# A change to a kernel

A Trainium2 kernel in raw Bass. Each change is traced through the code before it is run; then its result is given, and at the end why.

## The inputs

From the reference program:

~~~python
kernel_name = 'mk_macaron_d4_jaxref_r8_44bd70'
~~~

The reference program's inputs, by name, type and shape:

~~~text
L0_attn_x: float32 [4, 1024, 128]
L0_attn_w_qkv: float32 [384, 128]
L0_attn_b_qkv: float32 [384]
L0_attn_w_out: float32 [128, 128]
L0_attn_b_out: float32 [128]
L0_ffn_w1_w: float32 [512, 128]
L0_ffn_w1_s: float32 [512]
L0_ffn_w2_w: float32 [512, 128]
L0_ffn_w2_s: float32 [512]
L0_ffn_h1_w: float32 [512, 512]
L0_ffn_h1_s: float32 [512]
L0_ffn_h2_w: float32 [512, 512]
L0_ffn_h2_s: float32 [512]
L0_ffn_w3_w: float32 [128, 512]
L0_ffn_w3_s: float32 [128]
L1_attn_in_proj_w: float32 [512, 128]
L1_attn_conv_w: float32 [256, 1, 4]
L1_attn_conv_b: float32 [256]
L1_attn_x_proj_w: float32 [32, 256]
L1_attn_dt_proj_w: float32 [256, 256]
L1_attn_dt_proj_b: float32 [256]
L1_attn_out_proj_w: float32 [128, 256]
L1_attn_A_log: float32 [16]
L1_attn_D_param: float32 [256]
L1_ffn_gate_w: float32 [8, 128]
L1_ffn_gate_b: float32 [8]
L1_ffn_w1: float32 [8, 128, 128]
L1_ffn_b1: float32 [8, 128]
L1_ffn_w2: float32 [8, 128, 128]
L1_ffn_b2: float32 [8, 128]
L1_ffn_w3: float32 [8, 128, 128]
L1_ffn_b3: float32 [8, 128]
L2_attn_in_proj_w: float32 [256, 128]
L2_attn_conv_w: float32 [128, 2]
L2_attn_conv_b: float32 [128]
L2_attn_x_proj_w: float32 [96, 128]
L2_attn_dt_proj_w: float32 [128, 64]
L2_attn_dt_proj_b: float32 [128]
L2_attn_A_log: float32 [128, 16]
L2_attn_Dp: float32 [128]
L2_attn_out_proj_w: float32 [128, 128]
L2_attn_mnorm_g: float32 [128]
L2_attn_mnorm_b: float32 [128]
L2_attn_n1_g: float32 [128]
L2_attn_n1_b: float32 [128]
L2_attn_n2_g: float32 [128]
L2_attn_n2_b: float32 [128]
L2_attn_n3_g: float32 [128]
L2_attn_n3_b: float32 [128]
L2_attn_ffn_w1: float32 [512, 128]
L2_attn_ffn_w2: float32 [128, 512]
L2_attn_fe_w: float32 [128, 128]
L2_attn_fe_b: float32 [128]
L2_ffn_router_w: float32 [128, 8]
L2_ffn_w1: float32 [8, 128, 128]
L2_ffn_w2: float32 [8, 128, 128]
L2_ffn_shared_gate_up: float32 [128, 256]
L2_ffn_shared_down: float32 [128, 128]
L2_ffn_shared_gate_w: float32 [128, 1]
L3_attn_Wq: float32 [128, 128]
L3_attn_Wk: float32 [128, 128]
L3_attn_Wv: float32 [128, 128]
L3_attn_Wp: float32 [128, 128]
L3_attn_bp: float32 [128]
L3_attn_conv_w: float32 [128, 3]
L3_attn_conv_b: float32 [128]
L3_ffn_Wr: float32 [8, 128]
L3_ffn_br: float32 [8]
L3_ffn_W1: float32 [8, 512, 128]
L3_ffn_b1: float32 [8, 512]
L3_ffn_W2: float32 [8, 128, 512]
L3_ffn_b2: float32 [8, 128]
L3_ffn_gamma: float32 [128]
L3_ffn_beta: float32 [128]
~~~

## The kernel

This version passes the check below. Parts that the changes do not touch are left out, as marked.

~~~python
import concourse.bass as bass
from concourse import mybir
from collections import namedtuple
P = 128
T = 4096
NB, S = 4, 1024
C = 512
NC_ = T // C
TILE = 128
TPC = C // TILE
NH, HD = 16, 8
E8 = 8
# ... lines 13 to 31 left out
N3 = {"q": 0, "k": 128, "v": 256, "p": 384}
# ... lines 33 to 75 left out
Norm = namedtuple("Norm", "at key src ready pair dst free gain bias pace centred twin", defaults=(1.0, False, None))
# ... lines 77 to 90 left out
    out, before = {}, {}
# ... lines 92 to 94 left out
        before[place] = release
# ... lines 96 to 98 left out
    out, before = {}, {}
# ... lines 100 to 102 left out
        before[place] = release
    return out
def build(nc, x_t, w0, w1, w2, w3, n0, n1, n2, n3, rw, cols, rows, mats, rope, zero, out):
# ... lines 106 to 178 left out
    w3n = at("attn3_weights", [P, N3_COLS], F32, nat + 4 * (N1_COLS + N2_COLS))
    assert place[0] <= 229344, place[0]
    psum = nc.alloc_psum_tensor("banks", [P, 8, C], F32)
# ... lines 182 to 200 left out
    def col(name, i=0):
        return colv[:, COLS[name] + i:COLS[name] + i + 1]
    def chunk(c):
        return X[:, c * C:(c + 1) * C]
    ident = matf[:, 0:P]
# ... lines 206 to 208 left out
        for half in range(2):
# ... lines 210 to 217 left out
        eng.matmul(o, wh, hi, start=first, stop=False)
        eng.matmul(o, wl, hi, start=False, stop=False)
        return eng.matmul(o, wh, lo, start=False, stop=last)
    on_pe, on_act, on_dve, on_pool, on_sp = [], [], [], [], []
    x_ready = [lambda c=c: (x_in[c], 16 if c < 2 else 32) for c in range(NC_)]
    norms, xn_uses = [], []
# ... lines 224 to 233 left out
    def sp_setup(eng):
        yield 0.0
        eng.dma_start(chunk(0), x_t[:, 0:C]).then_inc(x_in[0], 16)
        eng.dma_start(matf[:, :], mats[:, 0:KEPT_MATS]).then_inc(s.mats_in, 16)
        eng.dma_start(colv[:, :], cols).then_inc(s.mats_in, 16)
        eng.dma_start(chunk(1), x_t[:, C:2 * C]).then_inc(x_in[1], 16)
# ... lines 240 to 242 left out
        for half in range(2):
# ... lines 244 to 246 left out
        for c in range(2, NC_):
            yield 16.0 + 8 * (c // 2)
            eng.dma_start(chunk(c), x_t[:, c * C:(c + 1) * C]).then_inc(x_in[c], 16)
# ... lines 250 to 258 left out
        eng.tensor_tensor(tanh_cols[:, 0:4], colv[:, COLS["s1"]:COLS["s1"] + 4], halves[:, :],
                          ALU.mult).then_inc(s.const_ready)
# ... lines 261 to 294 left out
        out, before = [], {}
# ... lines 296 to 305 left out
    def pe_norm_in(eng):
        for n, (m, (b, free)) in enumerate(zip(norms, norm_banks())):
# ... lines 308 to 316 left out
            for t in range(TPC):
                sl = slice(t * TILE, (t + 1) * TILE)
# ... lines 319 to 349 left out
    def dve_norm_flat(eng):
        for n, (m, (b, _)) in enumerate(zip(norms, norm_banks())):
# ... lines 352 to 358 left out
            for t in range(TPC):
                sl = slice(t * TILE, (t + 1) * TILE)
# ... lines 361 to 363 left out
    def act_norm_rows(eng):
        for n, (m, (b, _)) in enumerate(zip(norms, norm_banks())):
# ... lines 366 to 372 left out
            if m.twin:
                eng.wait_ge(*m.twin())
                for t in range(TPC):
                    sl = slice(t * TILE, (t + 1) * TILE)
                    eng.activation(flat_once[:, sl], psum[:, b, sl], ACT.Copy, scale=rstd[:, k, 1, t:t + 1])
            for t in range(TPC):
                sl, r = slice(t * TILE, (t + 1) * TILE), t + TPC if m.twin else t
                z = eng.activation(flat[:, k, sl], psum[:, b, sl], ACT.Copy, scale=rstd[:, k, 1, r:r + 1])
            z.then_inc(s.norm_rows)
    def pe_norm_back(eng):
        for n, (m, (b, _)) in enumerate(zip(norms, norm_banks())):
            yield m.at + 6.6 * m.pace
            eng.wait_ge(*norm_scaled(n))
            for t in range(TPC):
                sl = slice(t * TILE, (t + 1) * TILE)
# ... lines 388 to 433 left out
        for k, (when, before, dst, src) in enumerate(staged):
# ... lines 435 to 441 left out
        for k, (when, before, dst, src) in enumerate(staged):
# ... lines 443 to 481 left out
        begin = ffn_b[i] - (28.0 if i else 25.0) if i % NC_ == 0 else ffn_b[i] - FFN_US - 16.0
        norms.append(Norm(begin, key, lambda: chunk(c), x_ready[c], lambda: (s.ffn_gt, 4 * i + 4), None, None, None, None))
        x_ready[c] = lambda: (s.ffn_done, i + 1)
# ... lines 485 to 566 left out
        for i, begin in enumerate(ffn_b):
# ... lines 568 to 591 left out
    def act_ffn_hidden(eng):
        for i, begin in enumerate(ffn_b):
            for o in range(8):
# ... lines 595 to 599 left out
                if j == 64:
                    eng.wait_ge(s.found_out0, 64 * NB)
                    eng.wait_ge(s.found_out1, 64 * NB)
# ... lines 603 to 607 left out
        for i, begin in enumerate(ffn_b):
# ... lines 609 to 628 left out
    def dve_ffn_last(eng):
        for i in range(len(ffn_b)):
            yield ffn_last_at(i) + 3.0
            xs = chunk(i % NC_)
# ... lines 633 to 647 left out
    for half in range(2):
        for i in range(TPC * (half + 1)):
            q0 = max(0, i * TILE - half * C)
# ... lines 651 to 655 left out
    STEPS = [(*step[:6], GROUP_US * step[6] / us_, GROUP_US * step[7] / us_) for step in STEPS]
# ... lines 657 to 670 left out
    SEARCH = [(i, 0, 2, 0, (i + 1) * TILE) for i in range(2)] + \
# ... lines 672 to 688 left out
        begin = group_at[4 * b]
        for half in range(2):
# ... lines 691 to 726 left out
    def sp_attn_setup(eng):
        yield 60.0
        eng.dma_start(rope_t[:, :, :], rope).then_inc(s.at_in, 16)
        eng.dma_start(w0n[:, :], n0).then_inc(s.at_in, 16)
# ... lines 731 to 745 left out
    def pe_ring(eng):
        for n, (when, key) in enumerate(items):
# ... lines 748 to 750 left out
            elif ring_slot[n]:
# ... lines 752 to 763 left out
            elif kind == "v":
# ... lines 765 to 768 left out
            elif kind == "search":
# ... lines 770 to 772 left out
                i, j0, per, k0, k1 = SEARCH[m]
                diag, width = k1 == (i + 1) * TILE, k1 - k0
                for j in range(per):
                    for side in range(2):
                        h = 2 * (j0 + j) + side
                        z = eng.matmul(ring_bank(n, side)[:, j * width:(j + 1) * width], q_of(g, h, i * TILE, (i + 1) * TILE),
                                       k_of(g, h, k0, k1), start=True, stop=not diag, tile_position=(64 * side, 0))
# ... lines 780 to 782 left out
            elif kind == "turn":
                g = key[1]
                eng.wait_ge(s.at_top, g + 1)
                z = eng.matmul(bank[0:32, 0:TILE], gr_t[:, 0, 256 * (g % 2):256 * (g % 2) + 32], ident, start=True, stop=True)
# ... lines 787 to 791 left out
    def dve_ring(eng):
        for n, (when, key) in enumerate(items):
# ... lines 794 to 797 left out
            if kind == "proj":
# ... lines 799 to 802 left out
                for table in range(2):
                    z = eng.scalar_tensor_tensor(out=turned(t, table), in0=ring_bank(n, table),
                                                 scalar=col(("bq", "bqs", "bk", "bks")[2 * side + table]),
                                                 in1=rope_t[:, table, half * C:half * C + C], op0=ALU.add, op1=ALU.mult)
                z.then_inc(s.ring_free)
            elif kind == "v":
# ... lines 809 to 814 left out
                for t in range(TPC):
                    v = eng.tensor_tensor(rows_v[:, t, :, 0:HD],
                                          bank[:, t * TILE:(t + 1) * TILE].rearrange("p (h c) -> p h c", c=HD),
                                          rowv[:, ROWS["bv"]:ROWS["bv"] + P].rearrange("p (h c) -> p h c", c=HD), ALU.add)
                v.then_inc(s.ring_free)
            elif kind == "search":
                _, g, m = key
                i, j0, per, k0, k1 = SEARCH[m]
                if m == 0 and g >= 2:
                    eng.wait_ge(s.shift_out, 16 * (g - 1))
                b0 = 1 + 2 * ring_slot[n]
                o = best_of(g)[:, :, i] if k0 == 0 else rest_of(g)[:, :, i - 4]
                eng.tensor_reduce(o.rearrange("p (n s) -> p s n", s=2)[:, :, j0:j0 + per],
                                  psum[:, b0:b0 + 2, 0:per * (k1 - k0)].rearrange("p s (n c) -> p s n c", n=per), AX.X,
# ... lines 829 to 832 left out
            elif kind == "turn":
                eng.tensor_scalar(low_of(key[1]), bank[0:32, 0:TILE], -1.0, None, ALU.mult).then_inc(s.ring_free)
            else:
                xs = chunk(2 * key[1] + key[2])
                eng.scalar_tensor_tensor(out=xs, in0=bank, scalar=col("bo"), in1=xs, op0=ALU.add,
                                         op1=ALU.add).then_inc(s.ring_free)
    def turns():
        for b in range(NB):
# ... lines 841 to 843 left out
    def pool_turned(eng):
        for t, b, half, side, when in turns():
            t0, t1 = turned(t, 0), turned(t, 1)
            yield when + 3.4
            eng.wait_ge(s.ring_free, ring_no["proj", b, half, side] + 1)
            eng.tensor_tensor(t0, t0, t1, ALU.add).then_inc(s.at_full)
            yield when + 6.0
            eng.wait_ge(s.at_hi, t + 1)
            eng.tensor_tensor(t1, t0, parts_t[:, t % 2, 0, :], ALU.subtract).then_inc(s.at_rest)
            yield when + 9.0
            eng.wait_ge(s.at_mid, t + 1)
            eng.tensor_tensor(parts_t[:, t % 2, 2, :], t1, parts_t[:, t % 2, 1, :], ALU.subtract).then_inc(s.at_parts)
    def act_turned(eng):
        for t, b, half, side, when in turns():
# ... lines 858 to 866 left out
        for t, b, half, side, when in turns():
# ... lines 868 to 872 left out
    def sp_stacks(eng):
        for g in range(GROUPS):
# ... lines 875 to 882 left out
            for h in range(2):
                for side, order in ((0, Q_PART), (1, K_PART)):
                    for n, part in enumerate(order):
                        at_ = 64 * h + HD * n
                        src = parts_d[b, side, part].rearrange("(j h d) t -> h d j t", h=2, d=HD)[h, :, 2 * (g % 4):2 * (g % 4) + 2]
                        dst = qs_t[at_:at_ + HD, k, :, :] if side == 0 else ks_t[at_:at_ + HD, k, h:4:2, :]
# ... lines 889 to 905 left out
    def units():
        for g in range(GROUPS):
            for n, (half, i, q0, diag, u0, count, _, _) in enumerate(STEPS):
# ... lines 909 to 921 left out
        bank = min(score_used, key=score_used.get)
# ... lines 923 to 932 left out
    def pe_scores(eng):
        for u, g, when, n, of in units():
            half, i, q0, diag = STEPS[n][:4]
            width = C - q0
# ... lines 937 to 941 left out
            elif score_at[u] == 0:
                eng.wait_ge(*normed(("at", NC_ - 1)))
            elif score_at[u] in (3, 4):
# ... lines 945 to 948 left out
            bank, cols_ = psum[:, score_at[u], :], slice(half * C + q0, half * C + C)
# ... lines 950 to 958 left out
    def act_exp(eng):
        for u, g, when, n, of in units():
# ... lines 961 to 969 left out
            eng.activation(weight_tile(u)[:, 0:width], psum[:, score_at[u], 0:width], ACT.Exp,
                           scale=HD ** -0.5).then_inc(s.at_exp)
    diag_units = [u0 + k for half, i, q0, diag, u0, count, _, _ in STEPS if diag for k in range(count)]
# ... lines 973 to 983 left out
    def pe_rows(eng):
        for g in range(GROUPS):
            for n, (half, i, q0, diag, u0, count, _, _) in enumerate(STEPS):
# ... lines 987 to 998 left out
                per, width = 4 // count, C - q0
                for k in range(4):
                    c9 = 9 * (4 * (g % 4) + k)
                    y = eng.matmul(psum[32 * k:32 * k + 32, 7, q0:C], v_of(g // 4)[:, i, c9:c9 + 32],
# ... lines 1003 to 1005 left out
    def act_found(eng):
        for g in range(GROUPS):
            for half in range(2):
# ... lines 1009 to 1012 left out
                elif g == 0 and half == 0:
                    eng.wait_ge(s.ffn_w3, NC_)
                eng.activation(found(g % 4, half), psum[:, 7, :], ACT.Copy).then_inc(s.at_acc)
    def sp_found(eng):
        for g in range(GROUPS):
            for half in range(2):
# ... lines 1019 to 1027 left out
                eng.dma_start(den_t, found_d[b, half, :, HD, :].rearrange("h (j c) -> h j c", c=64)).then_inc(s.den_in, 16)
# ... lines 1029 to 1032 left out
                eng.dma_start(num_t, found_d[b, half, :, 0:HD, :]).then_inc(s.num_in, 16)
# ... lines 1034 to 1038 left out
                eng.dma_start(recs_t, rec_d[b, half][:, None, :].broadcast_to([NH, HD, C])).then_inc(s.rec_in, 16)
    def halves_of_batches():
        for b in range(NB):
# ... lines 1042 to 1066 left out
    for c in range(NC_):
        x_ready[c] = lambda c=c: (s.ring_free, ring_no["out", c // 2, c % 2] + 1)
# ... lines 1069 to 1090 left out
    def pe_bias(eng):
# ... lines 1092 to 1094 left out
        for e in range(E8):
            z = eng.matmul(psum[:, 1, e:e + 1], w1k[:, e, :], col("l1b2", e), start=True, stop=True)
# ... lines 1097 to 1099 left out
        eng.matmul(psum[0:E8, 1, P:2 * P], bias1[:, 0, :], ident, start=True, stop=True).then_inc(s.bias_turn)
# ... lines 1101 to 1112 left out
    def sp_native(eng):
# ... lines 1114 to 1116 left out
        eng.dma_start(w1n[:, :], n1).then_inc(s.nat_in, 16)
        eng.dma_start(w2n[:, :], n2).then_inc(s.nat_in, 16)
        eng.dma_start(w3n[:, :], n3).then_inc(s.nat_in, 16)
# ... lines 1120 to 1153 left out
    def pe_gates(eng):
        base = 0
        for n, (when, kind, key) in enumerate(gated):
# ... lines 1157 to 1168 left out
            for t in range(TPC):
                sl, o0 = slice(t * TILE, (t + 1) * TILE), 2 * ne * t
                eng.matmul(psum[:, gate_bank(n), o0:o0 + 2 * ne], hi[:, sl], routerr[:, w:w + 2 * ne], start=True, stop=False)
                z = eng.matmul(psum[:, gate_bank(n), o0:o0 + ne + ne % 2], lo[:, sl], routerr[:, w:w + ne + ne % 2], start=False, stop=True)
# ... lines 1173 to 1176 left out
            eng.matmul(psum[0:TPC * ne, gate_bank(n), 0:TILE], gate_out_tile(n, kind), ident, start=True, stop=True).then_inc(s.gate_turn)
# ... lines 1178 to 1195 left out
    def dve_gates(eng):
        step, pows = 0, 0
        for n, (when, kind, key) in enumerate(gated):
# ... lines 1199 to 1279 left out
            elif kind == "l2":
# ... lines 1281 to 1350 left out
    def plan_moe(key, kind, c, begin, xp_release, keep=None, pace=1.0):
        at_ = begin - 22.0 - NORM_US * pace
        norms.append(Norm(at_, key, lambda: chunk(c), x_ready[c], xp_release, None, None, None, None, pace))
# ... lines 1354 to 1365 left out
    def plan_moe1(begin):
        for c in range(NC_):
# ... lines 1368 to 1374 left out
            x_ready[c] = lambda cc=cc: (s.m1_done, cc + 1)
    def m1_items(after):
        for cc, begin in enumerate(m1_at):
# ... lines 1378 to 1380 left out
        for cc, begin in enumerate(m1_at):
# ... lines 1382 to 1404 left out
    def act_m1_first(eng):
        for k, cc, e, when in m1_items(1.2):
# ... lines 1407 to 1413 left out
            eng.activation(p1_of(k)[0], psum[:, 2 + k % 2, :], ACT.Relu, bias=col("l1b1", e))
            eng.activation(h1_of(k), psum[:, 2 + k % 2, :], ACT.Relu, bias=col("l1b1", e)).then_inc(s.m1_h1)
# ... lines 1416 to 1459 left out
    def dve_m1_x(eng):
        for cc, begin in enumerate(m1_at):
            yield begin + M1_US * (E8 - 1) + 11.0
            xs = chunk(cc % NC_)
            eng.wait_ge(s.m1_z3, E8 * (cc + 1))
            eng.tensor_tensor(xs, psum[:, 6, :], xs, ALU.add).then_inc(s.m1_done)
# ... lines 1466 to 1470 left out
    ACROSS = (0, 2, 4, 6, 1, 3, 5, 7)
# ... lines 1472 to 1474 left out
    def numbered(names):
        return {name: n + 1 for n, name in enumerate(names.split())}
    MA_PE = numbered("in0 in1 gate0 gate1 dt0 dt1 bc bs bg out")
    MA_ACT = numbered("tail0 tail1 silu0 sz0 silu1 sz1 abs0 abs1 exp0 exp1 ln0 ln1 bt g")
    MA_DVE = numbered("conv0 conv1 m0 m1 m0a dt0 m1a dt1 ct gm y0a y0 y1a y1 x")
# ... lines 1480 to 1485 left out
    for i, c in enumerate(ACROSS):
        norms.append(Norm(ma_at[i] - 15.0, ("ma", i), lambda c=c: chunk(c), x_ready[c], None, None, None, None, None, 1.25))
        xn_uses.append((ma_at[i] - 15.0, ("ma", i), lambda i=i: ma_pe(i, "gate1")))
        x_ready[c] = lambda i=i: ma_dve(i, "x")
    def ma_tile(i, name):
        return wa_t[:, 8 * (i % MA_LANES) + ("xc0", "xc1", "sz0", "sz1", "a0", "m0", "a1", "m1").index(name), :]
# ... lines 1492 to 1497 left out
    for bank, uses in MA_BANKS.items():
# ... lines 1499 to 1501 left out
        before = ma_bank[i, name][1]
# ... lines 1503 to 1516 left out
    def act_ma_front(eng, chunks):
        for i in chunks:
# ... lines 1519 to 1523 left out
            for blk in range(2):
# ... lines 1525 to 1527 left out
                eng.activation(t, t, ACT.Silu, bias=col("m1cb", blk)).then_inc(ma_act(i, f"silu{blk}")[0])
# ... lines 1529 to 1533 left out
    def dve_ma_conv(eng, chunks):
        for i in chunks:
            count = 6 * i
            c = ACROSS[i]
            for blk in range(2):
# ... lines 1539 to 1545 left out
                eng.tensor_scalar(t, v, col("m1conv", 6 + blk), None, ALU.mult).then_inc(s.ma_conv)
                count += 1
                for d in range(1, 4):
                    w = col("m1conv", 2 * (3 - d) + blk)
# ... lines 1550 to 1562 left out
    def pe_ma_back(eng, chunks):
        for i in chunks:
# ... lines 1565 to 1589 left out
            eng.matmul(psum[:, 3, :], ones[0:16, :], ma_tile(i, "a1")[0:16, :], start=True, stop=True).then_inc(ma_pe(i, "bg")[0])
# ... lines 1591 to 1597 left out
    def act_ma_back(eng, chunks):
        for i in chunks:
            a0, a1 = ma_tile(i, "a0"), ma_tile(i, "a1")
            yield ma_at[i] + 16.0
            eng.wait_ge(*ma_pe(i, "dt0"))
            eng.activation(a0, psum[:, 4, :], ACT.Abs, bias=col("m1dtb", 0)).then_inc(ma_act(i, "abs0")[0])
            yield ma_at[i] + 18.2
            eng.wait_ge(*ma_pe(i, "dt1"))
            eng.activation(a1, psum[:, 5, :], ACT.Abs, bias=col("m1dtb", 1)).then_inc(ma_act(i, "abs1")[0])
            for o, a in enumerate((a0, a1)):
# ... lines 1608 to 1610 left out
            for o, a in enumerate((a0, a1)):
# ... lines 1612 to 1617 left out
            eng.activation(a0[0:16, :], psum[0:16, 6, :], ACT.Copy).then_inc(ma_act(i, "bt")[0])
            yield ma_at[i] + 37.2
            eng.wait_ge(*ma_pe(i, "bg"))
            eng.activation(a0, psum[:, 3, :], ACT.Copy).then_inc(ma_act(i, "g")[0])
    def dve_ma_back(eng, chunks):
        for i in chunks:
            a, m = (ma_tile(i, "a0"), ma_tile(i, "a1")), (ma_tile(i, "m0"), ma_tile(i, "m1"))
            xc, sz = (ma_tile(i, "xc0"), ma_tile(i, "xc1")), (ma_tile(i, "sz0"), ma_tile(i, "sz1"))
            for o in range(2):
                yield ma_at[i] + 17.5 + 2.3 * o
                eng.wait_ge(*ma_act(i, f"abs{o}"))
                eng.tensor_scalar(m[o], psum[:, 4 + o, :], col("m1dtb", o), 0.0, ALU.add, ALU.max).then_inc(ma_dve(i, f"m{o}")[0])
# ... lines 1630 to 1644 left out
            for k in range(2):
                yield ma_at[i] + 40.3 + 2.2 * k
                eng.wait_ge(*ma_dve(i, "gm"))
                eng.scalar_tensor_tensor(out=xc[k], in0=xc[k], scalar=col("m1D", k), in1=g, op0=ALU.mult,
# ... lines 1649 to 1653 left out
            xs = chunk(ACROSS[i])
            eng.wait_ge(*ma_pe(i, "out"))
            eng.tensor_tensor(xs, psum[:, 5, :], xs, ALU.add).then_inc(ma_dve(i, "x")[0])
# ... lines 1657 to 1664 left out
    def plan_moe2(begin):
        for c in range(NC_):
# ... lines 1667 to 1669 left out
            for e in range(9):
                u = 9 * cc + e
                assert len(spread) == m2_u(u)
                spread.append((m2_at[cc] + M2_US * e + (2.6 if e < 8 else 4.6), ("m2", cc), e, (s.m2_z2, u + 1)))
            x_ready[c] = lambda cc=cc: (s.m2_done, cc + 1)
    def m2_items(after, shared=0.0):
        for cc, begin in enumerate(m2_at):
            for e in range(9):
                yield 9 * cc + e, cc, e, begin + M2_US * e + after + (shared if e == 8 else 0.0)
    def pe_m2_first(eng):
        for k, cc, e, when in m2_items(0.0):
# ... lines 1681 to 1688 left out
            elif k == 72:
                eng.wait_ge(s.m2_h, 72)
                eng.wait_ge(*mb_dve(7, "yd"))
            elif k == 73:
                eng.wait_ge(s.m2_up, 8)
                eng.wait_ge(s.st_h, NS * NC_)
            elif e == 1:
                eng.wait_ge(s.m2_up, cc)
            elif e == 0:
# ... lines 1698 to 1741 left out
    def pe_m2_second(eng):
        for k, cc, e, when in m2_items(5.0, 1.0):
# ... lines 1744 to 1749 left out
            eng.matmul(psum[:, m2_acc(cc)[0], :], w2k[:, e, :], gt_of(m2_u(k)), start=e == 0, stop=e == 8).then_inc(s.m2_z2)
    def dve_m2_x(eng):
        for cc, begin in enumerate(m2_at):
            yield begin + M2_US * 8 + 7.6
            xs = chunk(cc % NC_)
            eng.wait_ge(s.m2_z2, 9 * (cc + 1))
            eng.tensor_tensor(xs, psum[:, m2_acc(cc)[0], :], xs, ALU.add).then_inc(s.m2_done)
# ... lines 1757 to 1765 left out
    MB_PE = numbered("s x z d bc dt out f0 f1 f2 f3 g fe")
    MB_ACT = numbered("sc tail cv silu sz d cr b0 abs m b1 exp ln b2 oc h0 h1 h2 h3")
    MB_DVE = numbered("conv r0 r1 dl u yd addf fb")
# ... lines 1769 to 1802 left out
    MISC = (("s", 12.0, "act", "sc"), ("x", 16.0, "dve", "conv"), ("z", 17.5, "act", "sz"), ("d", 25.0, "act", "d"),
            ("bc", 28.5, "dve", "r0"), ("dt", 30.5, "act", "m"), ("out", 99.7, "act", "oc"), ("f0", 139.0, "act", "h0"),
# ... lines 1805 to 1808 left out
        for name, after, who, step in MISC:
# ... lines 1810 to 1816 left out
    for i, c in enumerate(ACROSS):
        t0 = mb_at[i]
        norms.append(Norm(t0, ("h", i), lambda c=c: chunk(c), x_ready[c], None, None, None, col("n1g"), col("n1b"), PACE, True,
                          (lambda i=i: mb_pe(i - 1, "s")) if i else (lambda: (s.m1_z2, 128))))
        xn_uses.append((t0, ("h", i), lambda i=i: mb_pe(i, "z")))
        norms.append(Norm(t0 + 106.0, ("m", i), lambda i=i: sz_of(i), lambda i=i: mb_act(i, "oc"), None, None, None,
                          col("mg"), col("mb"), PACE, True))
        xn_uses.append((t0 + 106.0, ("m", i), lambda i=i: (s.mb_addm, i + 1)))
        norms.append(Norm(t0 + 124.0, ("f", i), lambda i=i: src_of(i), lambda i=i: (s.mb_addm, i + 1), None, None, None,
                          col("n2g"), col("n2b"), PACE, True))
        xn_uses.append((t0 + 124.0, ("f", i), lambda i=i: mb_pe(i, "g")))
        norms.append(Norm(t0 + 163.0, ("e", i), lambda i=i: src_of(i), lambda i=i: mb_dve(i, "addf"), None, None, None,
                          col("n3g"), col("n3b"), PACE, True))
        xn_uses.append((t0 + 163.0, ("e", i), lambda i=i: mb_pe(i, "fe")))
        x_ready[c] = lambda i=i: (s.mb_x, i + 1)
    def pe_mb(eng, chunks):
        for i in chunks:
            for name, after, _, _ in MISC:
# ... lines 1835 to 1841 left out
                if name == "s":
                    eng.wait_ge(*norm_scaled(norm_no["h", i]))
                    for t in range(TPC):
                        sl = slice(t * TILE, (t + 1) * TILE)
                        z = eng.transpose(bank[:, sl], flat_once[:, sl], ident)
                elif name == "x":
                    eng.wait_ge(*normed(("h", i)))
                    z = eng.matmul(bank, w2n[:, 0:P], xn(("h", i)), start=True, stop=True)
                elif name == "z":
                    z = eng.matmul(bank, w2n[:, P:2 * P], xn(("h", i)), start=True, stop=True)
                elif name == "d":
                    eng.wait_ge(*mb_act(i, "silu"))
                    z = eng.matmul(bank[0:64, :], w2n[:, N2["xdt"]:N2["xdt"] + 64], xc_of(i), start=True, stop=True)
                elif name == "bc":
                    z = eng.matmul(bank[0:96, :], w2n[:, N2["xbc"]:N2["xbc"] + 96], xc_of(i), start=True, stop=True)
                elif name == "dt":
                    eng.wait_ge(*mb_act(i, "d"))
                    z = eng.matmul(bank, w2n[0:64, N2["dt"]:N2["dt"] + P], d64, start=True, stop=True)
                elif name == "out":
                    eng.wait_ge(s.mb_yz, i + 1)
                    z = eng.matmul(bank, w2n[:, N2["o"]:N2["o"] + P], xc_of(i), start=True, stop=True)
                elif name == "g":
# ... lines 1864 to 1868 left out
                elif name == "fe":
# ... lines 1870 to 1877 left out
    def act_mb(eng, chunks):
        for i in chunks:
# ... lines 1880 to 1893 left out
            eng.activation(xc_of(i), misc_bank(i, "x"), ACT.Copy, scale=col("m2conv", 1)).then_inc(sem)
            yield t0 + 22.5
            eng.wait_ge(*mb_dve(i, "conv"))
            eng.activation(xc_of(i), xc_of(i), ACT.Silu, bias=col("m2cb")).then_inc(sem)
# ... lines 1898 to 1916 left out
            eng.activation(u_of(i), misc_bank(i, "dt"), ACT.Abs, bias=col("m2dtb")).then_inc(sem)
            if i >= 2:
                eng.wait_ge(s.st_da, NS * (i - 1))
            eng.activation(dl_of(i), misc_bank(i, "dt"), ACT.Relu, bias=col("m2dtb")).then_inc(sem)
            yield t0 + 36.0
            eng.wait_ge(*mb_dve(i, "r0"))
# ... lines 1923 to 1931 left out
            eng.wait_ge(*mb_dve(i, "r1"))
# ... lines 1933 to 1942 left out
    def dve_mb(eng, chunks):
        for i in chunks:
# ... lines 1945 to 1949 left out
            taken = eng.scalar_tensor_tensor(out=xc[:, 1:C], in0=v[:, 0:C - 1], scalar=col("m2conv", 0), in1=xc[:, 1:C],
                                             op0=ALU.mult, op1=ALU.add)
            if c % 2:
                eng.wait_ge(*mb_act(ACROSS.index(c - 1), "tail"))
                taken = eng.scalar_tensor_tensor(out=xc[:, 0:1], in0=tails[:, c - 1, 0, 3:4], scalar=col("m2conv", 0),
# ... lines 1955 to 1957 left out
            eng.wait_ge(*mb_act(i, "b0"))
            if i:
                eng.wait_ge(*mb_act(i - 1, "b2"))
            eng.tensor_tensor(rest_t[0:96, :], misc_bank(i, "bc")[0:96, :], bcb[0:96, :], ALU.subtract).then_inc(sem)
            yield t0 + 38.5
            eng.wait_ge(*mb_act(i, "b1"))
# ... lines 1964 to 1972 left out
            eng.scalar_tensor_tensor(out=xc, in0=xc, scalar=col("m2D"), in1=psum[:, 2, :], op0=ALU.mult,
# ... lines 1974 to 1979 left out
            eng.scalar_tensor_tensor(out=src, in0=misc_bank(i, "fe"), scalar=col("feb"), in1=src, op0=ALU.add,
                                     op1=ALU.add).then_inc(sem)
    def pool_mb(eng, chunks):
        for i in chunks:
# ... lines 1984 to 1992 left out
            eng.tensor_tensor(chunk(c), chunk(c), src, ALU.add).then_inc(s.mb_x)
# ... lines 1994 to 2010 left out
    def pe_state_zb(eng):
        for q, i, n, when in state_items(-3.2):
# ... lines 2013 to 2015 left out
            elif q == 1:
                eng.wait_ge(s.gate_step, M2_FIRST_GATES)
            elif q == 2:
# ... lines 2019 to 2021 left out
            if n == 0:
                eng.wait_ge(*mb_act(i, "b2"))
# ... lines 2024 to 2073 left out
    def pe_state_sum(eng):
        for q, i, n, when in state_items(6.8):
# ... lines 2076 to 2084 left out
            eng.matmul(psum[:, 2, :], ident, cc_of(q), start=n == 1, stop=n == NS - 1).then_inc(s.st_acc)
    def pe_fold(eng):
# ... lines 2087 to 2089 left out
        for o in range(4):
            w = N2["f1"] + o * P
            z = eng.transpose(psum[:, 6, o * P:(o + 1) * P], w2n[:, w:w + P], ident)
# ... lines 2093 to 2119 left out
    def plan_moe3(begin):
        for c in range(NC_):
            cc = len(m3_at)
            t0 = begin + M3_CHUNK * c
            m3_at.append(t0)
            plan_moe(("m3", cc), "l3", c, t0, lambda cc=cc: (s.m3_z1, 4 * E8 * (cc + 1)), lambda cc=cc: (s.m3_done, cc + 1))
            for e in range(E8):
                assert len(spread) == m3_u(E8 * cc + e)
                u = E8 * cc + e
                spread.append((t0 + 4 * M3_US * (e + 1) + 5.1, ("m3", cc), e, (s.moe_add, u + 1)))
            norms.append(Norm(t0 + 54.0, ("y", cc), lambda cc=cc: xn(("m3", cc)),
                              lambda cc=cc: (s.moe_add, E8 * (cc + 1)), None, lambda cc=cc: xn(("m3", cc)), None,
                              col("l3g"), col("l3be")))
            x_ready[c] = lambda cc=cc: (s.m3_done, cc + 1)
    def m3_blocks(after):
        for cc, begin in enumerate(m3_at):
# ... lines 2136 to 2143 left out
    def pe_m3_first(eng):
        for j, cc, e, f, when in m3_blocks(0.0):
# ... lines 2146 to 2152 left out
            elif j == 1:
# ... lines 2154 to 2156 left out
            if j == 256:
                eng.wait_ge(*la_dve(3, "kp1"))
            if j == 257:
                eng.wait_ge(*la_act(3, "vc1"))
            hi, lo = pair_of(("m3", cc))
            split_mm(eng, psum[:, 2 + j % 2, :], parts(w3r[:, e, :, :], f * P), hi, lo, True, True).then_inc(s.m3_z1)
    def act_m3(eng):
        for j, cc, e, f, when in m3_blocks(1.2):
# ... lines 2165 to 2168 left out
            else:
                eng.wait_ge(s.m2_z2, 144)
            if j >= 4:
                eng.wait_ge(s.m3_lo, j - 3)
            bias = col("l3b1", 4 * e + f)
# ... lines 2174 to 2181 left out
    def pe_m3_second(eng):
        for j, cc, e, f, when in m3_blocks(4.2):
# ... lines 2184 to 2187 left out
            elif f == 0 and k == 1:
                eng.wait_ge(s.m2_done, 15)
            elif f == 0:
                eng.wait_ge(s.moe_wt, k - 1)
            if k in (64, 65) and f == 0:
                eng.wait_ge(*la_dve(3, "dm1" if k == 64 else "x1"))
# ... lines 2194 to 2196 left out
    def dve_m3_weighed(eng):
        for j, cc, e, f, when in m3_blocks(5.1):
            if f == 3:
# ... lines 2200 to 2202 left out
                eng.wait_ge(s.m3_z2, j + 1)
                eng.wait_ge(*gate_ready(u))
                eng.scalar_tensor_tensor(out=gt_of(u), in0=psum[:, 4 + k % 2, :], scalar=col("l3b2", e), in1=gt_of(u),
                                         op0=ALU.add, op1=ALU.mult).then_inc(s.moe_wt)
    def pool_m3_add(eng):
        for j, cc, e, f, when in m3_blocks(6.1):
            if f == 3:
                k, total = j // 4, xn(("m3", cc))
                yield when
                eng.wait_ge(s.moe_wt, k + 1)
                if k:
                    eng.wait_ge(s.moe_add, k)
                eng.tensor_tensor(total, total, gt_of(m3_u(k)), ALU.add).then_inc(s.moe_add)
    def dve_m3_x(eng):
        for cc, begin in enumerate(m3_at):
            yield begin + 54.0 + NORM_US
            xs = chunk(cc % NC_)
            eng.wait_ge(*normed(("y", cc)))
            eng.scalar_tensor_tensor(out=xs, in0=xn(("m3", cc)), scalar=0.5, in1=xs, op0=ALU.mult,
                                     op1=ALU.add).then_inc(s.m3_done)
    on_pe += [pe_m3_first, pe_m3_second]
    on_act += [act_m3]
# ... lines 2225 to 2236 stand in the diff
        return (s.la_act0, s.la_act1)[b % 2], len(LA_ACT) * (b // 2) + LA_ACT[name]
    def la_dve(b, name):
        return (s.la_dve0, s.la_dve1)[b % 2], len(LA_DVE) * (b // 2) + LA_DVE[name]
    def la_tile(b, name):
        if name[0] == "q":
            return nat_t[:, 2 * (b % 2) + int(name[1]), :]
        return wb_t[:, 9 * (b % 2) + ("x0", "x1", "k0", "k1", "l0", "l1").index(name), :]
    LA_V = P + 4
    la_wide = [wb_t[:, 9 * k + 6:9 * k + 9, :].rearrange("p n c -> p (n c)") for k in range(2)]
    def la_values(b, t):
        return la_wide[b % 2][:, LA_V * t:LA_V * t + P + 1]
    def la_state(b, c0, c1):
        return la_wide[b % 2][:, LA_V * 8 + c0:LA_V * 8 + c1]
    def la_rec(b, half):
# ... lines 2251 to 2263 stand in the diff
        eng.wait_ge(s.m2_done, 16)
        for k in range(2):
            eng.memset(la_wide[k][:, 0:LA_V * 8], 1.0).then_inc(s.la_ones)
    def pe_la(eng, batches):
        for b in batches:
            t0 = la_at[b]
            for half in range(2):
                x, k = la_tile(b, f"x{half}"), la_tile(b, f"k{half}")
                begin = t0 + 6.8 * half
                yield begin
                eng.wait_ge(*normed(("la", 2 * b + half)))
                if half:
                    eng.wait_ge(*la_dve(b, "kp0"))
                elif b:
                    eng.wait_ge(*la_dve(b - 1, "kp1"))
                else:
                    eng.wait_ge(s.m3_h, 256)
                for t in range(TPC):
                    z = eng.matmul(psum[:, 2, t * TILE:(t + 1) * TILE], x[:, t * TILE:(t + 1) * TILE],
                                   w3n[:, N3["k"]:N3["k"] + P], start=True, stop=True)
                z.then_inc(la_pe(b, "k0")[0])
                yield begin + 1.2
# ... lines 2286 to 2292 stand in the diff
                z.then_inc(la_pe(b, "v0")[0])
                yield begin + 2.4
                if half:
                    eng.wait_ge(*la_dve(b, "qp0"))
                elif b:
                    eng.wait_ge(*la_dve(b - 1, "qp1"))
                eng.matmul(psum[:, 6, :], w3n[:, N3["q"]:N3["q"] + P], x, start=True, stop=True).then_inc(la_pe(b, "q0")[0])
                yield begin + 5.2
                eng.wait_ge(*la_dve(b, f"kp{half}"))
                eng.wait_ge(*la_act(b, f"vc{half}"))
                if half == 0:
                    if b:
                        eng.wait_ge(*la_dve(b - 1, "dm1"))
                    else:
                        eng.wait_ge(s.moe_wt, 64)
                        eng.wait_ge(s.la_ones, 2)
                for t in range(TPC):
                    z = eng.matmul(psum[:, 4, 0:P + 1], k[:, t * TILE:(t + 1) * TILE], la_values(b, TPC * half + t),
# ... lines 2311 to 2339 stand in the diff
            for half in range(2):
                begin = la_at[b] + 6.8 * half
                done = la_act(b, "c0")[0]
                for n, name in enumerate("kq"):
                    tile, bank = la_tile(b, f"{name}{half}"), psum[:, (2, 6)[n], :]
                    yield begin + (1.3, 3.6)[n]
                    eng.wait_ge(*la_pe(b, f"{name}{half}"))
                    eng.activation(tile, bank, ACT.Relu, scale=-1.0).then_inc(done)
                    yield begin + (2.0, 4.3)[n]
                    eng.wait_ge(*la_act(b, f"{name}r{half}"))
                    eng.activation(tile, tile, ACT.Exp, scale=-1.0).then_inc(done)
                    if n == 0:
                        yield begin + 2.7
                        eng.wait_ge(*la_pe(b, f"v{half}"))
                        if half == 0 and b < 2:
                            eng.wait_ge(s.la_ones, 2)
                        to = la_wide[b % 2][:, LA_V * TPC * half:LA_V * TPC * (half + 1)].rearrange("p (t c) -> p t c", c=LA_V)
                        eng.activation(to[:, :, 0:P], psum[:, 3, :].rearrange("p (t c) -> p t c", c=P), ACT.Copy).then_inc(done)
                yield begin + 5.0
                eng.activation(la_tile(b, f"l{half}"), la_tile(b, f"x{half}"), ACT.Identity, scale=col("c3w", 1),
                               bias=col("c3b")).then_inc(done)
    def dve_la(eng, batches):
        for b in batches:
            done = la_dve(b, "x0")[0]
            for half in range(2):
                x, loc, other = la_tile(b, f"x{half}"), la_tile(b, f"l{half}"), la_tile(b, f"x{1 - half}")
                begin = la_at[b] + 6.8 * half
                for n, name in enumerate("kq"):
                    tile, bank = la_tile(b, f"{name}{half}"), psum[:, (2, 6)[n], :]
                    yield begin + (2.9, 5.1)[n]
                    eng.wait_ge(*la_act(b, f"{name}e{half}"))
                    eng.scalar_tensor_tensor(out=tile, in0=bank, scalar=0.0, in1=tile, op0=ALU.max, op1=ALU.add).then_inc(done)
                n = "ab"[half]
                yield begin + 5.9
                eng.wait_ge(*la_act(b, f"c{half}"))
                eng.wait_ge(*normed(("la", 2 * b + 1)))
                eng.scalar_tensor_tensor(out=loc[:, 1:C], in0=x[:, 0:C - 1], scalar=col("c3w", 0), in1=loc[:, 1:C],
                                         op0=ALU.mult, op1=ALU.add).then_inc(done)
                eng.wait_ge(*la_dve(b, n + "0"))
                eng.scalar_tensor_tensor(out=loc[:, 0:C - 1], in0=x[:, 1:C], scalar=col("c3w", 2), in1=loc[:, 0:C - 1],
                                         op0=ALU.mult, op1=ALU.add).then_inc(done)
                eng.wait_ge(*la_dve(b, n + "1"))
                j, o, w = (0, C - 1, 0) if half else (C - 1, 0, 2)
                eng.scalar_tensor_tensor(out=loc[:, j:j + 1], in0=other[:, o:o + 1], scalar=col("c3w", w),
                                         in1=loc[:, j:j + 1], op0=ALU.mult, op1=ALU.add).then_inc(done)
            yield la_at[b] + 13.4
            eng.wait_ge(*la_pe(b, "kv1"))
# ... lines 2387 to 2410 stand in the diff
    on_pe += la_parts(pe_la)
# ... lines 2412 to 2418 stand in the diff
    pairs = [m for m in norms if m.pair]
    pair_no.update({m.key: k for k, m in enumerate(pairs)})
    xp_at.update(ring_of([(m.at, m.key, m.pair) for m in pairs],
                         lambda i, key: (2, 0, 1)[key[1] % 3] if key[0] == "m2" else i % 2))
    def sp_out(eng):
        yield 1e6
        for c in range(NC_):
            eng.wait_ge(*x_ready[c]())
            eng.dma_start(out[:, c * C:(c + 1) * C], chunk(c)).then_inc(s.out_done, 16)
        eng.wait_ge(s.out_done, 16 * NC_)
    on_sp.append(sp_out)
    with nc.Block() as block:
        @block.sync
        def _(eng):
            weave([part(eng) for part in on_sp])
        @block.tensor
        def _(eng):
            weave([part(eng) for part in on_pe])
        @block.scalar
        def _(eng):
            weave([part(eng) for part in on_act])
        @block.vector
# ... lines 2441 to 2445 left out
def kernel(**inputs):
# ... lines 2447 to 2463 left out
    packed = {
# ... lines 2465 to 2471 left out
        "n0": side(lhs(wq), lhs(wq[swap]), lhs(wk), lhs(wk[swap]), lhs(wv), lhs(g["L0_attn_w_out"])),
        "n1": side(lhs(g["L1_attn_in_proj_w"]), lhs(g["L1_attn_dt_proj_w"]), lhs(g["L1_attn_x_proj_w"]),
# ... lines 2474 to 2481 left out
    cols = {"s1": g["L0_ffn_w1_s"], "s2": g["L0_ffn_w2_s"], "h1s": g["L0_ffn_h1_s"], "h2s": g["L0_ffn_h2_s"],
# ... lines 2483 to 2489 left out
            "feb": g["L2_attn_fe_b"], "c3w": g["L3_attn_conv_w"].T, "c3b": g["L3_attn_conv_b"], "bp": g["L3_attn_bp"],
# ... lines 2491 to 2498 left out
    packed["mats"] = side((i == j).astype(f), (i // HD == j // HD).astype(f), num.astype(f), den.astype(f),
                          ((i == j) - f(1 / P)).astype(f), np.where(j > i, f(NEG), f(0)), np.where(j < i, f(NEG), f(0)),
                          ((i % 32 == np.arange(32)) & (i < 96)).astype(f))
    dims = np.arange(0, HD, 2, dtype=f)
    inv = (f(1) / f(10000.0) ** (dims / f(HD))).astype(f)
    ang = np.arange(S, dtype=f)[:, None] * inv[None, :]
    feat = np.arange(P)
    cos, sin = np.cos(ang).astype(f)[:, feat % HD // 2].T, np.sin(ang).astype(f)[:, feat % HD // 2].T
# ... lines 2507 to 2518 left out
    return np.ascontiguousarray(r.results[0]["out_x"].T).reshape(NB, S, P)
~~~

## The check

Each version is built for the chip and then run in the instruction-level simulator with its race detector on. The run must end, and the outputs must be finite and agree with the reference within bounds. A version can fail by a data race, a semaphore race, a deadlock, NaN or inf, wrong values, a read of memory that it has not written, or a refusal by the build. The simulator fills memory that was never written with NaN and refuses most reads of bytes that still belong to an earlier tile. The race detector takes semaphore waits and drains, with what follows from them, as order. Queue order serves between TensorE's matmuls and transposes, except in the row-tile case below; on another engine it does not order a compute instruction's write after an earlier compute instruction's read, whatever the distance. It also counts as data races, when nothing orders them, two engines on one PSUM bank and 32-partition quadrant, reads included; two matmuls from different row tiles of one tiling mode into one bank and quadrant; and two Pool instructions in which different Q7 cores both read or both write the same 16 partitions, the cores being counted from each operand's start partition. A wait on an engine's compute instruction covers its earlier compute instructions. Most reads of SBUF or PSUM bytes last written under another tensor's name are refused, padding included.

## Change 1, to the kernel above

~~~diff
--- before.py
+++ after.py
@@ -2225,12 +2225,12 @@
     on_dve += [dve_m3_lo, dve_m3_weighed, dve_m3_x]
     on_pool += [pool_m3_add]
     plan_moe3(m2_at[-1] + M2_CHUNK + 2.0)
-    LA_US = 24.0
+    LA_US = 22.0
     T_LA = m3_at[-1] + M3_CHUNK + 1.0
     la_at = [T_LA + LA_US * b for b in range(NB)]
-    LA_PE = numbered("k0 v0 q0 kv0 k1 v1 q1 kv1 n0 t0 p0 n1 t1 p1")
+    LA_PE = numbered("k0 v0 q0 kv0 k1 v1 q1 kv1 n0 n1 t0 t1 p0 p1")
     LA_ACT = numbered("kr0 ke0 vc0 qr0 qe0 c0 kr1 ke1 vc1 qr1 qe1 c1")
-    LA_DVE = numbered("kp0 qp0 a0 a1 a2 kp1 qp1 b0 b1 b2 mk mk2 dm0 dr0 r0 s0 x0 dm1 dr1 r1 s1 x1")
+    LA_DVE = numbered("kp0 qp0 a0 a1 a2 kp1 qp1 b0 b1 b2 mk mk2 dm0 dr0 r0 dm1 dr1 r1 s0 x0 s1 x1")
     def la_pe(b, name):
         return (s.la_pe0, s.la_pe1)[b % 2], len(LA_PE) * (b // 2) + LA_PE[name]
     def la_act(b, name):
@@ -2251,13 +2251,15 @@
         return la_state(b, 160 + 64 * half, 224 + 64 * half)
     def la_den(half):
         return psum[:, 4, 256 + 64 * half:320 + 64 * half]
+    def la_out(half):
+        return psum[:, (3, 5)[half], :]
     heads_16 = heads[:, 0:P:HD]
     for b in range(NB):
         for half in range(2):
             c = 2 * b + half
-            norms.append(Norm(la_at[b] - 26.0 + 9.0 * half, ("la", c), lambda c=c: chunk(c), x_ready[c], None,
+            norms.append(Norm(la_at[b] - 29.0 + 10.0 * half, ("la", c), lambda c=c: chunk(c), x_ready[c], None,
                               lambda b=b, half=half: la_tile(b, f"x{half}"),
-                              (lambda b=b: la_dve(b - 2, "x1")) if b >= 2 else (lambda: (s.m2_z2, 144)), None, None))
+                              (lambda b=b: la_dve(b - 2, "x1")) if b >= 2 else (lambda: (s.m2_z2, 144)), None, None, 1.5))
             x_ready[c] = lambda b=b, half=half: la_dve(b, f"x{half}")
     def pool_la_ones(eng):
         yield T_LA - 60.0
@@ -2286,7 +2288,7 @@
                 if half:
                     eng.wait_ge(*la_act(b, "vc0"))
                 elif b:
-                    eng.wait_ge(*la_act(b - 1, "vc1"))
+                    eng.wait_ge(*la_dve(b - 1, "x0"))
                 for t in range(TPC):
                     z = eng.matmul(psum[:, 3, t * TILE:(t + 1) * TILE], x[:, t * TILE:(t + 1) * TILE],
                                    w3n[:, N3["v"]:N3["v"] + P], start=True, stop=True)
@@ -2311,29 +2313,30 @@
                                    start=half == 0 and t == 0, stop=half == 1 and t == TPC - 1)
                 z.then_inc(la_pe(b, "kv0")[0])
             for half in range(2):
-                q, rows_ = la_tile(b, f"q{half}"), la_tile(b, f"k{half}")
-                begin = t0 + 14.2 + 8.3 * half
-                yield begin
-                if half:
-                    eng.wait_ge(*la_dve(b, "x0"))
-                else:
+                q = la_tile(b, f"q{half}")
+                yield t0 + 14.2 + 1.6 * half
+                if half == 0:
                     eng.wait_ge(*la_dve(b, "mk2"))
-                    if b:
-                        eng.wait_ge(*la_dve(b - 1, "x1"))
+                    eng.wait_ge(*la_act(b, "vc1"))
+                elif b:
+                    eng.wait_ge(*la_dve(b - 1, "x1"))
                 for t in range(TPC):
                     sl = slice(t * TILE, (t + 1) * TILE)
                     eng.matmul(la_den(half)[:, NH * t:NH * (t + 1)], q[:, sl], la_state(b, P, P + NH), start=True, stop=True)
-                    z = eng.matmul(psum[:, 5, sl], q[:, sl], la_state(b, 0, P), start=True, stop=True)
+                    z = eng.matmul(la_out(half)[:, sl], q[:, sl], la_state(b, 0, P), start=True, stop=True)
                 z.then_inc(la_pe(b, "n0")[0])
-                yield begin + 3.8
+            for half in range(2):
+                rows_ = la_tile(b, f"k{half}")
+                yield t0 + 18.2 + 1.8 * half
                 eng.wait_ge(*la_dve(b, f"r{half}"))
                 for t in range(TPC):
                     sl = slice(t * TILE, (t + 1) * TILE)
-                    z = eng.transpose(psum[:, 5, sl], rows_[:, sl], ident)
+                    z = eng.transpose(la_out(half)[:, sl], rows_[:, sl], ident)
                 z.then_inc(la_pe(b, "t0")[0])
-                yield begin + 6.3
+            for half in range(2):
+                yield t0 + 20.7 + 1.8 * half
                 eng.wait_ge(*la_dve(b, f"s{half}"))
-                eng.matmul(psum[:, 5, :], w3n[:, N3["p"]:N3["p"] + P], la_tile(b, f"l{half}"), start=True,
+                eng.matmul(la_out(half), w3n[:, N3["p"]:N3["p"] + P], la_tile(b, f"l{half}"), start=True,
                            stop=True).then_inc(la_pe(b, "p0")[0])
     def act_la(eng, batches):
         for b in batches:
@@ -2387,24 +2390,25 @@
             eng.tensor_tensor(la_state(b, 0, P), psum[:, 4, 0:P], heads, ALU.mult).then_inc(done)
             eng.tensor_scalar(la_state(b, P, P + NH), heads_16, psum[:, 4, P:P + 1], None, ALU.mult).then_inc(done)
             for half in range(2):
-                rows_, loc, rec = la_tile(b, f"k{half}"), la_tile(b, f"l{half}"), la_rec(b, half)
-                begin = la_at[b] + 14.2 + 8.3 * half
-                yield begin + 1.4
+                rows_, rec = la_tile(b, f"k{half}"), la_rec(b, half)
+                yield la_at[b] + 15.6 + 1.8 * half
                 eng.wait_ge(*la_pe(b, f"n{half}"))
                 eng.tensor_scalar(rec, la_den(half), 1e-6, None, ALU.max).then_inc(done)
                 eng.wait_ge(*la_dve(b, f"dm{half}"))
                 eng.reciprocal(rec, rec).then_inc(done)
                 eng.wait_ge(*la_dve(b, f"dr{half}"))
                 eng.tensor_tensor(rows_.rearrange("p (n d) -> p n d", d=HD),
-                                  psum[:, 5, :].rearrange("p (n d) -> p n d", d=HD),
+                                  la_out(half).rearrange("p (n d) -> p n d", d=HD),
                                   rec[:, :, None].broadcast_to([P, 64, HD]), ALU.mult).then_inc(done)
-                yield begin + 5.0
+            for half in range(2):
+                loc = la_tile(b, f"l{half}")
+                yield la_at[b] + 19.4 + 2.2 * half
                 eng.wait_ge(*la_pe(b, f"t{half}"))
-                eng.tensor_tensor(loc, psum[:, 5, :], loc, ALU.add).then_inc(done)
-                yield begin + 7.4
+                eng.tensor_tensor(loc, la_out(half), loc, ALU.add).then_inc(done)
+                yield la_at[b] + 21.5 + 2.2 * half
+                xs = chunk(2 * b + half)
                 eng.wait_ge(*la_pe(b, f"p{half}"))
-                xs = chunk(2 * b + half)
-                eng.scalar_tensor_tensor(out=xs, in0=psum[:, 5, :], scalar=col("bp"), in1=xs, op0=ALU.add,
+                eng.scalar_tensor_tensor(out=xs, in0=la_out(half), scalar=col("bp"), in1=xs, op0=ALU.add,
                                          op1=ALU.add).then_inc(done)
     def la_parts(part):
         return [lambda eng, k=k: part(eng, range(k, NB, 2)) for k in range(2)]
@@ -2412,7 +2416,7 @@
     on_act += la_parts(act_la)
     on_dve += la_parts(dve_la)
     on_pool.append(pool_la_ones)
-    plan_moe3(la_at[-1] + 20.0)
+    plan_moe3(la_at[-1] + 16.0)
     norms.sort(key=lambda m: m.at)
     norm_no.update({m.key: n for n, m in enumerate(norms)})
     xn_at.update(ring(xn_uses, range(3)))
~~~

### Trace

1. Hunks in diff order.
- `LA_US` 24.0 to 22.0, so `la_at` is spaced by 22. `LA_PE` becomes `... kv1 n0 n1 t0 t1 p0 p1`. `LA_DVE` becomes `... mk mk2 dm0 dr0 r0 dm1 dr1 r1 s0 x0 s1 x1`. These touch the values on `s.la_pe0/1` and `s.la_dve0/1`.
- New `la_out(half)`: PSUM bank 3 for half 0, bank 5 for half 1. The `("la", c)` norms start at -29 + 10*half with a tenth argument of 1.5.
- The batch's first `v` matmul into bank 3 waits on `la_dve(b - 1, "x0")` instead of `la_act(b - 1, "vc1")`.
- `pe_la` tail: n0, n1, then t0, t1, then p0, p1, with new waits; banks 3, 4 and 5.
- `dve_la` tail: dm/dr/r for both halves, then s/x for both.
- `plan_moe3` begins at `la_at[-1] + 16.0` instead of +20.0; it uses banks 2 to 5.

2. Do the numbered names match issue order? In `pe_la` a generator issues k0 v0 q0 kv0 k1 v1 q1 kv1 (1 to 8), then n0=9, n1=10, t0=11, t1=12, p0=13, p1=14. The yields are at 14.2, 15.8, 18.2, 20.0, 20.7 and 22.5. Each group has one `then_inc`, on its last `z`. The list agrees. For batch 2 the same generator goes on at 14 + 1, as `len(LA_PE) * (b // 2)` gives.

3. DVE: after mk=11 and mk2=12 the first loop issues dm0=13, dr0=14, r0=15, dm1=16, dr1=17, r1=18. The second issues s0=19, x0=20, s1=21, x1=22. The list agrees. Yields 15.6, 17.4, 19.4, 21.5, 21.6, 23.7 rise. The names are consistent, so waits reach the intended instructions.

4. Norm tuple: the first ten fields are at, key, src, ready, pair, dst, free, gain, bias, pace. The call has ten arguments, so 1.5 lands on `pace`. For b=2 the norm is planned at la_at[0]+44-29 = la_at[0]+15, with free = `la_dve(0, "x1")` planned at +23.7. `pe_norm_back` is at +15+9.9 = +24.9. The line that waits on `free` is left out, so a queue cycle cannot be shown. The planned times alone do not suggest one.

5. Bank 3 within a batch. v1 is written after `vc0`. n0 writes bank 3 after `eng.wait_ge(*la_act(b, "vc1"))`, so the ACT read of v1 is over. For the next batch, v0 waits on x0 of b-1, and x0 is the last DVE read of `la_out(0)`. The PE queue is p0(b-1) at 20.7, k0(b) at 22.0, p1(b-1) at 22.5, v0(b) at 23.2. x0 depends only on p0, already issued. No cycle appears and this access is closed.

6. Bank 5. n1 for b≥1 waits on `la_dve(b - 1, "x1")`, the last reader of bank 5. For b=0 nothing new is waited on for half 1. The earlier TensorE work ordered by kv0's `s.moe_wt >= 64` covers the earlier m3 reads of bank 5. That closes bank 5 for n1.

7. Bank 4 is the other destination of n0 and n1. Both write `la_den(half)`:
`return psum[:, 4, 256 + 64 * half:320 + 64 * half]`
so half 0 uses columns 256 to 319 and half 1 columns 320 to 383, of the same bank on all 128 partitions. The reader of half 0 is
`eng.wait_ge(*la_pe(b, f"n{half}"))`
`eng.tensor_scalar(rec, la_den(half), 1e-6, None, ALU.max).then_inc(done)`.
For b=0 that waits for `s.la_pe0 >= 9`, which n0 alone satisfies. What holds n1 back from dm0?

8. In the new PE loop, half 1 executes `elif b: eng.wait_ge(*la_dve(b - 1, "x1"))` and no other wait. At b=0 it has none. At b=1 it has `s.la_dve0 >= 22`, from batch 0; at b=3, x1 of batch 2. None follows dm0 of its own batch. Within `pe_la`, n1 follows n0 (planned 14.2 and 15.8), and its waits before t0 come after n1. In the other direction dm0 waits for 9, not 10, so dm0 does not follow n1 either.

9. The removed wait was `if half: eng.wait_ge(*la_dve(b, "x0"))`. x0 came after dm0 in the old order, so it had ordered the second `la_den` write behind the DVE read of bank 4. Its removal leaves a TensorE write and a VectorE read of bank 4, all quadrants, with no order. Disjoint columns do not help. The Trainium skill's PSUM page says that two engines on the same bank and quadrant collide even at different addresses. This occurs in every batch.

10. Are the later DVE reads of the first half safe? r0 reads bank 3 after n0. t0 writes bank 3 after `r0`, and p0 after `s0`. t1 and p1 write bank 5 after `r1` and `s1`. dm1 reads bank 4 after n1, and the next batch's kv0 waits on dm1. Only dm0 against n1 is open in bank 4.

11. The following m3 stage: block j=256 writes bank 2 and j=257 writes bank 3, by `psum[:, 2 + j % 2, :]`. The guard for j=257 is unchanged: `eng.wait_ge(*la_act(3, "vc1"))`. That was right when bank 3's last LA use was `vc1`. Now batch 3 keeps n0, t0 and p0 results in bank 3 until x0, planned at la_at[3]+21.5. The m3 stage starts at la_at[3]+16, so j=257 is planned shortly after 16.

12. Does anything in j=257's path wait for x0 of batch 3? The printed waits are `la_dve(3, "kp1")` and `la_act(3, "vc1")`; the others in lines 2146 to 2156 are left out. Only the printed ones can be used. They allow m3 to write bank 3 while DVE's r0, s0 or x0 reads it, possibly overwriting the result. The guards k==64 on `dm1` (bank 4) and k==65 on `x1` (bank 5) still fit their banks.

13. Weighing. Steps 8 and 9 give a fault in batch 0 that depends on no left-out line: dm0 reads bank 4 and n1 writes bank 4, unordered on any schedule. Step 11 adds a second conflict in bank 3, later, which could also spoil values. Numbering and queue orders give no visible deadlock. The forecast is that the race detector reports a PSUM bank conflict between the TensorE n1 matmuls and the VectorE dm0 read.

Verdict before the run: it fails with a data race (chance of passing: 4 in 100).

### Result

The version failed with a data race.

~~~text
PsumBankConflict: PSUM bank conflict (core 0): DVE READ(banks) and the earlier PE WRITE(banks) both use PSUM bank 4, partitions 0-31, and nothing orders them: the earlier instruction is PE instruction #10470 and engine DVE is only synchronized with PE instructions through #10459.
Prior Instruction I-17353 :  PE Matmult out=[dt.float32@banks_set+2416:[[4096, 128], [1, 16]]] in=[dt.float32@attn3_tiles_96_set+4256:[[10752, 128], [1, 16]], dt.float32@spare_nat_97_set+896:[[3584, 128], [1, 128]]] start_tensor_calc=True stop_tensor_calc=True tile_size=(128, 128) tile_position=(0, 0) 
Current Instruction I-36921 : DVE TensorScalarPtr wait:S[la_pe0]>=9 out=[dt.float32@attn3_tiles_96_set+4288:[[10752, 128], [1, 64]]] in=[dt.float32@banks_set+2304:[[4096, 128], [1, 64]], 0.000001] op0=AluOpType.max reverse0=False op1=AluOpType.bypass reverse1=False apply_transpose=False is_tensor_scalar_addr=False is_scalar_tensor_tensor=False is_tensor_tensor_scan=False negate_second_output=False  update:S[la_dve0]++1
~~~

## Trying a fix

Steps 7 to 9 found it. I-17353, PE #10470, is the n1 write at byte 2416 of bank 4; I-36921 is dm0, waiting only for `la_pe0` 9, hence #10459. n1 needs dm0. Step 11's bank 3 guard is mended too, with `plan_moe3` placed behind p0.

~~~diff
--- before.py
+++ after.py
@@ -2158,5 +2158,5 @@
                 eng.wait_ge(*la_dve(3, "kp1"))
             if j == 257:
-                eng.wait_ge(*la_act(3, "vc1"))
+                eng.wait_ge(*la_dve(3, "x0"))
             hi, lo = pair_of(("m3", cc))
             split_mm(eng, psum[:, 2 + j % 2, :], parts(w3r[:, e, :, :], f * P), hi, lo, True, True).then_inc(s.m3_z1)
@@ -2319,6 +2319,8 @@
                     eng.wait_ge(*la_dve(b, "mk2"))
                     eng.wait_ge(*la_act(b, "vc1"))
-                elif b:
-                    eng.wait_ge(*la_dve(b - 1, "x1"))
+                else:
+                    eng.wait_ge(*la_dve(b, "dm0"))
+                    if b:
+                        eng.wait_ge(*la_dve(b - 1, "x1"))
                 for t in range(TPC):
                     sl = slice(t * TILE, (t + 1) * TILE)
@@ -2417,5 +2419,5 @@
     on_dve += la_parts(dve_la)
     on_pool.append(pool_la_ones)
-    plan_moe3(la_at[-1] + 16.0)
+    plan_moe3(la_at[-1] + 20.0)
     norms.sort(key=lambda m: m.at)
     norm_no.update({m.key: n for n, m in enumerate(norms)})
~~~

dm0 needs only n0, already queued, so n1 can wait for it. x0 covers every LA read of bank 3 before block 257. At +16 that wait would likely sit ahead of p0, planned at +20.7, and deadlock; at +20 block 257 likely falls behind p0. The left-out block spacing, norm banks and pace 1.5 remain the risks, but the visible orders hold, so a pass is likelier than not. Chance of passing: 77 in 100.

The patched version passed the check.

The pass confirms that the three hunks together satisfy the check; no chip ran it. The second hunk cures the n1 fault. The x0 guard and the return to 20.0 were not tested alone, and the latter's need rests on left-out spacing. The start at +20.0 is not itself behind p0, planned at +20.7; only block 257 likely is. 2416 is an element offset, not "byte 2416": 2048 + 256 + 64 + 48. The patch gives up n1 overlapping dm0 and the earlier `plan_moe3`. Making dm0 wait for n1 is another place.

## Why change 1 failed

The deciding rule is the check's one on two engines in one PSUM bank and 32-partition quadrant. In the passing kernel half 1 waited for x0 (17), which follows dm0 (13) on DVE. The Trainium skill's PSUM page states the hazard for silicon: if the accesses overlap, the chip raises `PSUM_COLLISION` and reads mostly return wrong data. A chip would be exposed to harm (not run).

The trace in hindsight. The forecast was right, and by the true cause; steps 7 to 9 decided it. Step 12 used only the printed waits and could not see the left-out ones, as it admits. Its bank 3 fault against m3's j = 257 is named by no run, so it stays likely. The patched version guards that block with x0 and starts m3 later, but no run shows what happens without these two lines. Its pass shows no deadlock from the renumbering of steps 2 and 3 or the norm times of step 4, with m3 at +20.0.

To carry over. When a change interleaves two halves that were serial, list every PSUM bank both halves use, including small side results in disjoint columns, and check that each access is ordered, before or after, against the other half's accesses to the same bank and quadrant by another engine.
